# Splitting the last output tile into two column halves across the tensor, vector and sync engines, and reordering the sync engine's closing waits

A Trainium2 kernel in raw Bass, reviewed for correctness before it was run.

## The reference

~~~python
import numpy as np
import jax
import jax.numpy as jnp
def _softmax(x, axis=-1):
    return jax.nn.softmax(x, axis=axis)
def _gelu(x):
    return jax.nn.gelu(x, approximate=True)
def _silu(x):
    return jax.nn.silu(x)
def _sigmoid(x):
    return jax.nn.sigmoid(x)
def _layernorm(x, axis=-1, eps=1e-05):
    m = jnp.mean(x, axis=axis, keepdims=True)
    v = jnp.var(x, axis=axis, keepdims=True)
    return (x - m) / jnp.sqrt(v + eps)
def _scatter_add(tgt, idx, src, axis=0):
    return tgt.at[idx].add(src)
def _segment_sum(src, seg, n):
    return jax.ops.segment_sum(src, seg, n)
kernel_name = 'mk_xattn_ffn_d1_seqx_r4_1e1269'
def setup_inputs(seed: int=0):
    np.random.seed(seed)
    _w = jnp.asarray
    def _rec_inputs():
        import jax
        import jax.numpy as jnp
        _rk = jax.random.key(seed)
        x = 0.01048 + 0.1018 * jax.random.normal(jax.random.fold_in(_rk, 1), (4, 512, 512), jnp.float32)
        _lenS = 512 - jax.random.randint(jax.random.fold_in(_rk, 7), (4,), 0, max(1, 512 // 4) + 1, jnp.int32)
        _lenS2 = 512 - jax.random.randint(jax.random.fold_in(_rk, 8), (4,), 0, max(1, 512 // 4) + 1, jnp.int32)
        _ctx_512P = jax.random.normal(jax.random.fold_in(_rk, 11), (4, 16, 128), jnp.float32)
        _ctx_512c = jax.random.dirichlet(jax.random.fold_in(_rk, 511), 0.3 * jnp.ones((16,), jnp.float32), (4, 512))
        _ctx_512t = jnp.einsum('bsk,bkd->bsd', _ctx_512c, _ctx_512P)
        _ctx_512t = _ctx_512t * jax.lax.rsqrt(jnp.mean(jnp.square(_ctx_512t)) + 1e-12) * 0.953939
        ctx_512 = -0.000292821 + 1.00034 * (_ctx_512t + 0.3 * jax.random.normal(jax.random.fold_in(_rk, 611), (4, 512, 128), jnp.float32))
        return (x, ctx_512)
    x, ctx_512 = _rec_inputs()
    def _L0_xattn_setup():
        import jax, jax.numpy as jnp
        import numpy as np
        LRELU_ALPHA = 0.2
        MASK_VAL = -10000000000.0
        B, N, F_IN = (4, 512, 128)
        H, F_OUT = (8, 64)
        F_HID = H * F_OUT
        def gat_layer(x, adj, W, a_self, a_neigh, b):
            feat = jnp.einsum('nf,hfo->hno', x, W)
            attn_self = jnp.einsum('hno,ho->hn', feat, a_self)
            attn_neigh = jnp.einsum('hno,ho->hn', feat, a_neigh)
            e = attn_self[:, :, None] + attn_neigh[:, None, :]
            e = jax.nn.leaky_relu(e, LRELU_ALPHA)
            e = e + MASK_VAL * (1.0 - adj)[None, :, :]
            alpha = jax.nn.softmax(e, axis=-1)
            out = jnp.einsum('hnm,hmo->hno', alpha, feat) + b[:, None, :]
            out = jnp.transpose(out, (1, 0, 2)).reshape(out.shape[1], -1)
            return jax.nn.elu(out)
        key = jax.random.key(seed)
        ks = jax.random.split(key, 10)
        feats = jax.random.normal(ks[0], (B, N, F_IN), dtype=jnp.float32)
        a = (jax.random.uniform(ks[1], (B, N, N)) < 0.01).astype(jnp.float32)
        adj = jnp.maximum(a, jnp.eye(N, dtype=jnp.float32)[None])
        s0 = 1.0 / np.sqrt(F_IN)
        s1 = 1.0 / np.sqrt(F_HID)
        return {'feats': feats, 'adj': adj, 'W0': jax.random.normal(ks[2], (H, F_IN, F_OUT), dtype=jnp.float32) * s0, 'a_self0': jax.random.normal(ks[3], (H, F_OUT), dtype=jnp.float32) * 0.1, 'a_neigh0': jax.random.normal(ks[4], (H, F_OUT), dtype=jnp.float32) * 0.1, 'b0': jnp.zeros((H, F_OUT), dtype=jnp.float32), 'W1': jax.random.normal(ks[5], (H, F_HID, F_OUT), dtype=jnp.float32) * s1, 'a_self1': jax.random.normal(ks[6], (H, F_OUT), dtype=jnp.float32) * 0.1, 'a_neigh1': jax.random.normal(ks[7], (H, F_OUT), dtype=jnp.float32) * 0.1, 'b1': jnp.zeros((H, F_OUT), dtype=jnp.float32)}
    _L0_xattn_all = _L0_xattn_setup()
    _L0_xattn_in = {k: v for k, v in _L0_xattn_all.items() if k in ('W0', 'a_self0', 'a_neigh0', 'b0', 'W1', 'a_self1', 'a_neigh1', 'b1')}
    del _L0_xattn_all
    def _L0_ffn_setup():
        import jax, jax.numpy as jnp
        import numpy as np
        NUM_EXPERTS = 4
        key = jax.random.key(seed)
        k1, k2, k3 = jax.random.split(key, 3)
        B, N, H = (8, 512, 512)
        E = NUM_EXPERTS
        I = H * 4 // E
        x = jax.random.normal(k1, (B, N, H), dtype=jnp.float32)
        gate_up_proj = jax.random.normal(k2, (E, H, 2 * I), dtype=jnp.float32) * 0.02
        down_proj = jax.random.normal(k3, (E, I, H), dtype=jnp.float32) * 0.02
        return {'x': x, 'gate_up_proj': gate_up_proj, 'down_proj': down_proj}
    _L0_ffn_all = _L0_ffn_setup()
    _L0_ffn_in = {k: v for k, v in _L0_ffn_all.items() if k in ('gate_up_proj', 'down_proj')}
    del _L0_ffn_all
    return {'x': x, 'ctx_512': ctx_512, 'L0_xattn_W0': _L0_xattn_in['W0'], 'L0_xattn_a_self0': _L0_xattn_in['a_self0'], 'L0_xattn_a_neigh0': _L0_xattn_in['a_neigh0'], 'L0_xattn_b0': _L0_xattn_in['b0'], 'L0_xattn_W1': _L0_xattn_in['W1'], 'L0_xattn_a_self1': _L0_xattn_in['a_self1'], 'L0_xattn_a_neigh1': _L0_xattn_in['a_neigh1'], 'L0_xattn_b1': _L0_xattn_in['b1'], 'L0_ffn_gate_up_proj': _L0_ffn_in['gate_up_proj'], 'L0_ffn_down_proj': _L0_ffn_in['down_proj']}
def reference(x, ctx_512, L0_xattn_W0, L0_xattn_a_self0, L0_xattn_a_neigh0, L0_xattn_b0, L0_xattn_W1, L0_xattn_a_self1, L0_xattn_a_neigh1, L0_xattn_b1, L0_ffn_gate_up_proj, L0_ffn_down_proj):
    import jax
    import jax.numpy as jnp
    def _L0_xattn_ref(feats, adj, W0, a_self0, a_neigh0, b0, W1, a_self1, a_neigh1, b1):
        import jax, jax.numpy as jnp
        import numpy as np
        LRELU_ALPHA = 0.2
        MASK_VAL = -10000000000.0
        B, N, F_IN = (4, 512, 128)
        H, F_OUT = (8, 64)
        F_HID = H * F_OUT
        def gat_layer(x, adj, W, a_self, a_neigh, b):
            feat = jnp.einsum('nf,hfo->hno', x, W)
            attn_self = jnp.einsum('hno,ho->hn', feat, a_self)
            attn_neigh = jnp.einsum('hno,ho->hn', feat, a_neigh)
            e = attn_self[:, :, None] + attn_neigh[:, None, :]
            e = jax.nn.leaky_relu(e, LRELU_ALPHA)
            e = e + MASK_VAL * (1.0 - adj)[None, :, :]
            alpha = jax.nn.softmax(e, axis=-1)
            out = jnp.einsum('hnm,hmo->hno', alpha, feat) + b[:, None, :]
            out = jnp.transpose(out, (1, 0, 2)).reshape(out.shape[1], -1)
            return jax.nn.elu(out)
        def per_graph(x, a):
            h = gat_layer(x, a, W0, a_self0, a_neigh0, b0)
            return gat_layer(h, a, W1, a_self1, a_neigh1, b1)
        return jax.vmap(per_graph)(feats, adj)
    def _L0_ffn_ref(x, gate_up_proj, down_proj):
        import jax, jax.numpy as jnp
        import numpy as np
        NUM_EXPERTS = 4
        B, N, H = x.shape
        E, _, two_I = gate_up_proj.shape
        I = two_I // 2
        G = N // E
        x4 = x.reshape(B, G, E, H)
        gu = jnp.einsum('bgeh,ehd->bged', x4, gate_up_proj)
        gate, up = (gu[..., :I], gu[..., I:])
        inter = jax.nn.silu(gate) * up
        out = jnp.einsum('bgei,eih->bgeh', inter, down_proj)
        return out.reshape(B, N, H)
    x = x + _L0_xattn_ref(ctx_512, _layernorm(x, axis=-1), L0_xattn_W0, L0_xattn_a_self0, L0_xattn_a_neigh0, L0_xattn_b0, L0_xattn_W1, L0_xattn_a_self1, L0_xattn_a_neigh1, L0_xattn_b1)
    x = x + _L0_ffn_ref(_layernorm(x, axis=-1), L0_ffn_gate_up_proj, L0_ffn_down_proj)
    return x
_drawn_inputs = setup_inputs
def setup_inputs(seed=0):
    import zlib
    import numpy as np
    out = dict(_drawn_inputs(seed))
    spreads = {'L0_xattn_b0': (0.0, 0.1), 'L0_xattn_b1': (0.0, 0.1)}
    factors = {}
    for name, (base, spread) in spreads.items():
        noise = np.random.default_rng([zlib.crc32(name.encode()), seed]).standard_normal(out[name].shape)
        drawn = base * np.exp(spread * noise) if base else spread * noise
        out[name] = jnp.asarray(drawn.astype(out[name].dtype))
    for name, factor in factors.items():
        out[name] = (out[name] * factor).astype(out[name].dtype)
    return out
~~~

## The kernel before

This version passed the check below.

Parts that the change does not touch are left out, as marked.

~~~python
from contextlib import ExitStack
import concourse.bass as bass
from concourse import mybir
F32 = mybir.dt.float32
F32R = mybir.dt.float32r
BF16 = mybir.dt.bfloat16
I32 = mybir.dt.int32
U32 = mybir.dt.uint32
ALU = mybir.AluOpType
ACT = mybir.ActivationFunctionType
AX = mybir.AxisListType
RMAX = bass.bass_isa.ReduceOp.max
RSUM = bass.bass_isa.ReduceOp.add
P = 128
RING = 9
HEXP = 4
YB = 3
WARM = 8
HI, LO = 0, 1
TERMS = ((HI, HI), (HI, LO), (LO, HI))
LN_EPS = 1e-5
MASK = 1e10
ROUNDINGS = 2.0 ** -20
UNDERFLOW = 110.0
GENERAL_SIGNALS = (
# ... lines 26 to 33 left out
class General:
# ... lines 35 to 44 left out
    def chunk_no(self, b, layer, c):
        return b * (1 + self.KC) + layer + c
    def sync(self, sp):
        t, s, d, B, E, KC, H = self.t, self.s, self.dram, self.B, self.E, self.KC, self.H
        flat = lambda v: v.rearrange("h o -> (h o)").partition_broadcast(P)
# ... lines 50 to 74 left out
        with sp.Fori(0, E) as e:
            sp.wait_ge(s["out_stored"], 1 + e * 16)
            sp.sem_inc(s["sp_waited"], 1)
            sp.wait_ge(s["down"], 1 + e * B)
# ... lines 79 to 83 left out
            sp.sem_inc(s["sp_waited"], 1)
            sp.dma_start(rows[e], t["x"][:, :, :]).then_inc(s["out_stored"], 16)
        sp.wait_ge(s["out_stored"], 1 + 16 * E)
    def gpsimd(self, pool):
        t, s, B, E, nc = self.t, self.s, self.B, self.E, self.nc
# ... lines 89 to 153 left out
    def vector(self, dve):
# ... lines 155 to 159 left out
        with dve.Fori(0, B) as b:
# ... lines 161 to 164 left out
            dve.wait_ge(s["adj"], 1 + b * E + E)
            nc.vector.tensor_scalar(mask, mask, -1.0, 1.0, ALU.mult, ALU.add).then_inc(s["one_minus"], 1)
            dve.wait_ge(s["one_minus"], 1 + b + 1)
            nc.vector.tensor_scalar(mask, mask, -MASK, None, ALU.mult).then_inc(s["mask"], 1)
            dve.wait_ge(s["mask"], 1 + b + 1)
            for layer in range(2):
# ... lines 171 to 187 left out
                with dve.Fori(0, H) as h:
# ... lines 189 to 193 left out
                    for e in range(E):
# ... lines 195 to 213 left out
                        nc.vector.scalar_tensor_tensor(t["att"][:, e, cols], bank[4][:, 0:FO], t["row"][:, 3:4],
                                                       t["bias"][:, cols], ALU.mult, ALU.add).then_inc(s["att"], 1)
                n = self.layer_no(b, layer)
                dve.wait_ge(s["att_exp"], 1 + n + 1)
# ... lines 218 to 223 left out
            dve.wait_ge(s["elu"], 1 + b * 2 + 2)
            nc.vector.tensor_tensor(every(t["x"]), every(t["x"]), every(t["att"]), ALU.add).then_inc(s["x2"], 1)
        with dve.Fori(0, E) as g:
            def free():
# ... lines 228 to 239 left out
            for b in range(B):
                dve.wait_ge(s["down"], 1 + g * B + (b + 1))
                nc.vector.tensor_tensor(t["x"][:, b, :], t["x"][:, b, :], bank[3][:, :], ALU.add)\
                    .then_inc(s["out"], 1)
    def tensor(self, pe):
        t, s, B, E, KC, H, FO, DI = self.t, self.s, self.B, self.E, self.KC, self.H, self.FO, self.DI
        nc, bank = self.nc, self.bank
# ... lines 247 to 318 left out
def build(nc, x, ctx, W0, a_self0, a_neigh0, b0, W1, a_self1, a_neigh1, b1, gate_up, down, out,
          ctx_t, W0_t, W1_t, b0_t, b1_t, gate_up_t, down_t):
    B, N, D = x.shape
    F_IN = ctx.shape[2]
    H, _, FO = W0.shape
    E = gate_up.shape[0]
    KC = D // P
    DI = down.shape[1]
# ... lines 327 to 331 left out
    y_table = [nc.dram_tensor(f"y_table{b}", [N, D], F32).ap() for b in range(B)]
    f_table = [nc.dram_tensor(f"f_table{b}", [N, 1], U32).ap() for b in range(B)]
    y_rows = [table.rearrange("(g t) d -> t g d", t=E) for table in y_table]
    f_rows = [table.rearrange("(g e) o -> g (e o)", e=E) for table in f_table]
    with ExitStack() as stack:
        def sem(name):
            return stack.enter_context(nc.semaphore(name))
        def sb_in(where):
            return lambda name, shape, dt=F32: where.enter_context(nc.sbuf_tensor(name, shape, dt))
# ... lines 341 to 391 left out
        BEFORE_WIDE = B * E * D + 4 * KC * D
        BEFORE_CTX = BEFORE_WIDE + 2 * KC * D + 4 * RING * D
# ... lines 394 to 440 left out
        bank = [stack.enter_context(nc.psum_tensor(f"bank{i}", [P, 512], F32)) for i in range(8)]
        Z_BANK = (0, 1, 2, 3, 4, 5, 6, 1, 4, 7, 6, 0, 4, 6, 3, 7)
        Y_BANK = (7, 0, 2, 3, 5, 1, 2, 3, 7, 5, 0, 1, 2, 6, 5, 0)
        XN_BANK = (4, 3, 3, 3, 2, 5, 3, 4, 4, 5, 1, 2, 6, 4, 3, 0)
        GATE_BANK = (4, 7, 5, 6, 2, 5, 2, 3, 3, 2, 7, 4, 6, 3, 3, 7)
        UP_BANK = (1, 2, 0, 0, 6, 0, 6, 0, 0, 6, 2, 0, 5, 6, 0, 1)
        IN_BANK = (6, 1, 1, 3)
        DOWN_BANK = (4, 7, 1, 7, 4, 7, 5, 1, 7, 1, 4, 2, 5, 4, 6, 3)
        SURE_BANK = 0
# ... lines 450 to 510 left out
        sure_counted = sem("sure_counted")
        flag_made = sem("flag_made")
        W1_v = W1.rearrange("h (c p) o -> p c h o", p=P)
        GU_v = gate_up.rearrange("e (k p) d -> e p k d", p=P)
        DN_v = down.rearrange("e (i p) d -> e p i d", p=P)
        FIRST_KINDS = (("G", 0), ("G", 1), ("G", 2), ("G", 3), ("D", 0), ("D", 1))
        KINDS = (("G", 0), ("G", 1), ("D", 0), ("G", 2), ("G", 3), ("D", 1))
        PER_E = len(KINDS)
        def kind_of(r):
            return (KINDS if r >= PER_E else FIRST_KINDS)[r % PER_E]
        def gu_ring(e, c):
            return PER_E * e + (KINDS if e else FIRST_KINDS).index(("G", c))
        def dn_ring(e, j):
            return PER_E * e + (KINDS if e else FIRST_KINDS).index(("D", j))
        R_LO_DVE = (1, 3, 5, 6, 7, 8, 11, 15, 19, 20, 23)
        H_LO_DVE = (0, 1, 2, 3, 9, 10, 14, 15)
        IN_LO_DVE = (4, 5, 6, 7, 8, 9, 10, 11)
        BELOW_DVE = (0, 2)
        def wait_r_lo(engine, r):
            if r in R_LO_DVE:
                engine.wait_ge(r_lo_dve, R_LO_DVE.index(r) + 1)
            else:
                engine.wait_ge(r_lo, r + 1 - sum(g < r for g in R_LO_DVE))
        def wait_h_lo(engine, n):
            if n in H_LO_DVE:
                engine.wait_ge(h_lo, H_LO_DVE.index(n) + 1)
            else:
                engine.wait_ge(h_lo_pool, n + 1 - sum(g < n for g in H_LO_DVE))
        def wait_in_lo(engine, n):
            if n in IN_LO_DVE:
                engine.wait_ge(in_lo_dve, IN_LO_DVE.index(n) + 1)
            else:
                engine.wait_ge(in_lo, n - KC + 1 - sum(g < n for g in IN_LO_DVE))
        gen_sems = {name: sem("gen_" + name) for name in GENERAL_SIGNALS}
        general = General(nc, gen, gen_sems, bank, dict(
            x=x_rows, ctx=ctx_rows, W0=W0, a_self0=a_self0, a_neigh0=a_neigh0, b0=b0, W1=W1_v, a_self1=a_self1,
            a_neigh1=a_neigh1, b1=b1, gate_up=GU_v, down=DN_v, out=out), (B, N, D, F_IN, H, FO, E, KC, DI))
        def unless_sure(engine, program):
            engine.wait_ge(flag_made, 1)
            n_sure = engine.value_load(flag[0:1, 0:1])
            with engine.If(n_sure < B * N):
                engine.wait_ge(out_stored, 16 * B * E)
                program(engine)
        def unless_sure_hinted(engine, program, mark):
            engine.wait_ge(flag_made, 1)
            n_sure = engine.value_load(flag[0:1, 0:1])
            name = f"general_{nc.next_id()}"
            engine.br_lt(n_sure, B * N, on_true=name + "_run", on_false=name + "_end").branch_hint(mark)
            with nc.body(name + "_run", valid_engines=[engine.engine]):
                engine.wait_ge(out_stored, 16 * B * E)
                program(engine)
                engine.br(name + "_end")
            nc.switch_bb(name + "_end")
        block = stack.enter_context(nc.Block(no_gpsimd_drain=True))
        @block.sync
        def _(sp):
            def load_ctx(b):
                sp.dma_start(ctxT[:, b, :], ctx_t[b]).then_inc(ctx_loaded[b], 16)
            def load_b1(_):
                sp.dma_start(b1_rows[:, :], b1_t).then_inc(b1_loaded, 16)
            def load_w(f):
                sp.dma_start(wide_raw[:, 2 * f - 2:2 * f, LO, :], W1_t[f - 1]).then_inc(w_loaded[f], 16)
            def load_x(b):
                sp.dma_start(x_sb[:, b, :, :], x_rows[b]).then_inc(x_loaded[b], 16)
            def load_r(r):
                if r >= RING:
                    e, (kind, c) = (r - RING) // PER_E, kind_of(r - RING)
                    if kind == "G":
                        sp.wait_ge(up_done, KC * e + (c + 1 if e else KC))
                    elif c == 0 and e:
                        sp.wait_ge(in_read, (KC - 1) * (e - 1) + 2)
                    else:
                        sp.wait_ge(down_done, B * (e + 1))
                kind, c = kind_of(r)
                src = gate_up_t[r // PER_E, c] if kind == "G" else down_t[r // PER_E, c]
                sp.dma_start(ring_raw[:, r % RING, LO, :], src).then_inc(ring_loaded[r % RING], 16)
            def store_y(n):
                sp.wait_ge(y_made, n + 1)
                sp.dma_start(y_rows[n // E][n % E], val[:, n % E, :]).then_inc(y_stored[n % E], 16)
            def store_f(b):
                sp.wait_ge(f_made, E * (b + 1))
                sp.dma_start(f_rows[b], f_row[:, b, :]).then_inc(f_stored[b], 16)
            def store_out(e, b):
                sp.wait_ge(out_made, B * e + b + 1)
                sp.dma_start(out_rows[b, e], x_sb[:, b, e, :]).then_inc(out_stored, 16)
            def again_ctx():
                for t in range(E):
                    sp.wait_ge(y_stored[t], 16 * B)
                sp.dma_start(val[:, :, :].rearrange("p b (t f) -> p b t f", t=E),
                             ctx_rows.rearrange("b g t f -> g b t f")).then_inc(again_loaded, 16)
            def again_w():
                sp.wait_ge(small_made, 1)
                sp.wait_ge(y_made, B * E)
                sp.dma_start(val[:, 0:2, :], W1_t[0]).then_inc(again_loaded, 16)
                sp.dma_start(val[:, 2:4, :], W1_t[1]).then_inc(again_loaded, 16)
                sp.dma_start(yexp[:, 0, :], W0_t).then_inc(again_loaded, 16)
                for j, a in enumerate((a_self0, a_neigh0, a_self1, a_neigh1)):
                    sp.dma_start(a_abs[:, j, :], a).then_inc(again_loaded, 16)
            def again_x(b):
                if b == 0:
                    sp.wait_ge(small_made, 6)
                else:
                    sp.wait_ge(xstat_made, E * b)
                sp.dma_start(val[:, :, :], x_rows[b]).then_inc(again_loaded, 16)
# ... lines 615 to 653 left out
            store_y(15)
            store_out(0, 0)
            again_ctx()
            load_r(9)
            load_r(10)
            load_r(11)
            store_out(0, 1)
            load_r(12)
            again_w()
            load_r(18)
            load_r(13)
            load_r(15)
            store_out(0, 2)
            store_out(0, 3)
            again_x(0)
            load_r(14)
            load_r(17)
            load_r(19)
            load_r(16)
            store_out(1, 0)
            load_r(20)
            again_x(1)
            store_out(1, 1)
            again_x(2)
            load_r(21)
            load_r(22)
            again_x(3)
            store_out(1, 2)
            store_out(1, 3)
            store_out(2, 0)
            load_r(23)
            store_out(2, 1)
            store_out(2, 2)
            store_out(2, 3)
            store_out(3, 0)
            store_out(3, 1)
            store_out(3, 2)
            store_out(3, 3)
            unless_sure(sp, general.sync)
            sp.wait_ge(out_stored, 16 * B * E)
        @block.gpsimd
        def _(pool):
            nc.gpsimd.memset(ones_bf[:, :], 1.0).then_inc(consts_made, 1)
            nc.gpsimd.memset(hexp[:, 0, :], 1.0).then_inc(consts_made, 1)
            nc.gpsimd.memset(ones[:, :], 1.0).then_inc(consts_made, 1)
            nc.gpsimd.memset(ident[:, :], 0.0).then_inc(consts_made, 1)
            nc.gpsimd.memset(minus_one[:, :], -1.0).then_inc(consts_made, 1)
            nc.gpsimd.memset(rowmax[:, :], 0.0).then_inc(consts_made, 1)
            nc.gpsimd.memset(minus_half[:, :], -0.5).then_inc(consts_made, 1)
            pool.wait_ge(consts_made, 7)
            nc.gpsimd.affine_select(out=ident[:, :], in_=ident[:, :], compare_op=ALU.not_equal, fill=1.0, base=0,
                                    pattern=[[-1, P]], channel_multiplier=1).then_inc(consts_made, 1)
            def r_low(r):
                pool.wait_ge(r_hi, r + 1)
                nc.gpsimd.tensor_tensor(ring[:, r % RING, LO, :], ring_raw[:, r % RING, LO, :],
                                        ring[:, r % RING, HI, :].bitcast(F32), ALU.subtract).then_inc(r_lo, 1)
            def h_low(b, c):
                n = KC * b + c
                pool.wait_ge(h_hi, n + 1)
                nc.gpsimd.tensor_tensor(hT[:, b % 2, c, LO, :], hexp[:, n % HEXP, :],
                                        hT[:, b % 2, c, HI, :].bitcast(F32), ALU.subtract).then_inc(h_lo_pool, 1)
            def follow(b, e):
                pool.wait_ge(f_stored[b], 16)
# ... lines 717 to 722 left out
            def gather(b, e):
# ... lines 724 to 729 left out
                nc.gpsimd.indirect_dma_start(
                    out=x_sb[:, b, e, :], out_offset=None, in_=y_table[b][:, :],
                    in_offset=bass.IndirectOffsetOnAxis(ap=ff_row[:, b, e:e + 1], axis=0),
                    compute_op=ALU.add).then_inc(gathered[b][e % 2], 16)
            def x2_inverse(e, b):
                last = b + 1 if e == 0 else b + 2
# ... lines 736 to 738 left out
            def inner_low(e, c):
                n = KC * e + c
                pool.wait_ge(in_hi, n + 1)
                nc.gpsimd.tensor_tensor(inner_parts[:, c, LO, :], sil[:, c, :],
                                        inner_parts[:, c, HI, :].bitcast(F32), ALU.subtract).then_inc(in_lo, 1)
            def x_inverse():
                pool.wait_ge(xmv_made, B * E + 1)
# ... lines 746 to 821 left out
        def _(act):
# ... lines 823 to 826 left out
            def r_high(r):
                act.wait_ge(ring_loaded[r % RING], 16 * (r // RING + 1))
                nc.scalar.copy(ring[:, r % RING, HI, :], ring_raw[:, r % RING, LO, :]).then_inc(r_hi, 1)
            def h_exp_of(b, c):
                n = KC * b + c
# ... lines 832 to 888 left out
            def first_inner_high(b):
# ... lines 890 to 892 left out
                if b >= 2:
                    act.wait_ge(down_done, b - 1)
                nc.scalar.copy(first_parts[:, b % 2, :, HI, :],
                               bank[IN_BANK[b]][:, :].rearrange("p (c g) -> p c g", c=KC)).then_inc(in_hi, 1)
# ... lines 897 to 905 left out
            def inner_high(e, c):
# ... lines 907 to 912 left out
                else:
                    act.wait_ge(down_done, B * e)
                nc.scalar.copy(inner_parts[:, c, HI, :], sil[:, c, :]).then_inc(in_hi, 1)
            act.dma_start(W0_f[:, :], W0_t).then_inc(w_loaded[0], 16)
            act.dma_start(b0_col[:, :], b0_t).then_inc(b0_loaded, 16)
# ... lines 918 to 1090 left out
        def _(dve):
# ... lines 1092 to 1097 left out
            def r_low(r):
                dve.wait_ge(r_hi, r + 1)
                nc.vector.tensor_tensor(ring[:, r % RING, LO, :], ring_raw[:, r % RING, LO, :],
                                        ring[:, r % RING, HI, :].bitcast(F32), ALU.subtract).then_inc(r_lo_dve, 1)
            def h_below(b, c):
                n = KC * b + c
# ... lines 1104 to 1106 left out
            def h_value(b, c):
                n = KC * b + c
                if n in BELOW_DVE:
                    dve.wait_ge(h_neg, BELOW_DVE.index(n) + 1)
                    nc.vector.scalar_tensor_tensor(hexp[:, n % HEXP, :], bank[Z_BANK[n]][:, :], b0_col[:, c:c + 1],
                                                   hexp[:, n % HEXP, :], ALU.add, ALU.max).then_inc(h_made, 1)
                else:
                    before = n - sum(g < n for g in BELOW_DVE)
# ... lines 1115 to 1120 left out
            def h_low(b, c):
# ... lines 1122 to 1127 left out
                else:
                    nc.vector.tensor_tensor(hT[:, b % 2, c, LO, :], hexp[:, n % HEXP, :],
                                            hT[:, b % 2, c, HI, :].bitcast(F32), ALU.subtract).then_inc(h_lo, 1)
            def y_value(n):
                dve.wait_ge(y_exp, n + 1)
# ... lines 1133 to 1136 left out
            def find_top(b, e):
                if e == 0:
                    dve.wait_ge(x_loaded[b], 16)
                nc.vector.max(top8[:, b, e, :], x_sb[:, b, e, :]).then_inc(top_found, 1)
            def find_row(b, e):
                dve.wait_ge(top_found, E * b + e + 1)
                nc.vector.max_index(found[:, b, e, :], top8[:, b, e, :], x_sb[:, b, e, :]).then_inc(row_found, 1)
            def rows(b):
                dve.wait_ge(row_found, E * (b + 1))
# ... lines 1146 to 1148 left out
            def x2_stats(e, b):
                dve.wait_ge(gathered[b][e % 2], 16 * (e // 2 + 1))
                nc.vector.bn_stats(x2stat[:, e, b, :], x_sb[:, b, e, :]).then_inc(x2stat_made, 1)
            def x2_moments(e, b):
                dve.wait_ge(x2stat_made, B * e + b + 1)
# ... lines 1154 to 1157 left out
            def normalize(e, b):
                dve.wait_ge(rstd_made, b + 1 if e == 0 else B + 2 * (e - 1) + b // 2 + 1)
                if e > 0:
                    dve.wait_ge(xn_turned, B * (e - 1) + b + 1)
                nc.vector.tensor_scalar(xn[:, b, :], x_sb[:, b, e, :], x2mv[:, e, b, 0:1], rstd[:, e, b:b + 1],
                                        ALU.subtract, ALU.mult).then_inc(xn_made, 1)
            def turned_low(e, b):
                n = B * e + b
                dve.wait_ge(xnT_hi, n + 1)
                turned = bank[XN_BANK[n]][:, :].rearrange("p (k g) -> p k g", k=KC)
                parts = first_xnT[:, b % 2, :, :, :] if e == 0 else xnT[:, (e - 1) % 2, :, :, b * P:(b + 1) * P]
                nc.vector.tensor_tensor(parts[:, :, LO, :], turned, parts[:, :, HI, :].bitcast(F32), ALU.subtract)\
                    .then_inc(xnT_lo, 1)
            def first_inner(b):
# ... lines 1172 to 1175 left out
            def first_inner_low(b):
                dve.wait_ge(in_hi, b + 1)
                nc.vector.tensor_tensor(first_parts[:, b % 2, :, LO, :],
                                        bank[IN_BANK[b]][:, :].rearrange("p (c g) -> p c g", c=KC),
                                        first_parts[:, b % 2, :, HI, :].bitcast(F32), ALU.subtract)\
                    .then_inc(first_in_lo, 1)
            def inner(e, c):
                n = KC * e + c
                dve.wait_ge(silu_made, n + 1)
                dve.wait_ge(up_done, n + 1)
                nc.vector.tensor_tensor(sil[:, c, :], bank[UP_BANK[n]][:, :], sil[:, c, :], ALU.mult)\
                    .then_inc(in_made, 1)
            def inner_low(e, c):
                n = KC * e + c
                dve.wait_ge(in_hi, n + 1)
                nc.vector.tensor_tensor(inner_parts[:, c, LO, :], sil[:, c, :],
                                        inner_parts[:, c, HI, :].bitcast(F32), ALU.subtract).then_inc(in_lo_dve, 1)
            def output(e, b):
                n = B * e + b
                dve.wait_ge(down_done, n + 1)
                dve.wait_ge(xn_made, n + 1)
                nc.vector.scalar_tensor_tensor(x_sb[:, b, e, :], x_sb[:, b, e, :], 1.0, bank[DOWN_BANK[n]][:, :],
                                               ALU.subtract, ALU.add).then_inc(out_made, 1)
            def ctx_maximum():
                dve.wait_ge(again_loaded, 16)
                dve.wait_ge(consts_made, 8)
                nc.vector.tensor_reduce(rowmax[:, 0:1], val[:, :, :], AX.XY, ALU.max, apply_absolute_value=True)\
                    .then_inc(small_made, 1)
            def small_maxima():
                dve.wait_ge(again_loaded, 16 * 8)
                nc.vector.tensor_reduce(rowsum[:, 0:1], yexp[:, 0, :], AX.X, ALU.max, apply_absolute_value=True)\
                    .then_inc(small_made, 1)
                nc.vector.tensor_reduce(rowsum[:, 1:1 + KC], val[:, :, :], AX.X, ALU.max, apply_absolute_value=True)\
                    .then_inc(small_made, 1)
                for layer in range(2):
                    nc.vector.tensor_reduce(rowmax[0:H, 1 + layer:2 + layer], a_abs[:, 2 * layer:2 * layer + 2, :],
                                            AX.XY, ALU.add, apply_absolute_value=True).then_inc(small_made, 1)
                nc.vector.tensor_reduce(rowmax[:, 3:4], b0_col[:, :], AX.X, ALU.max,
                                        apply_absolute_value=True).then_inc(small_made, 1)
            def x_stats(b, e):
                dve.wait_ge(again_loaded, 16 * (9 + b))
                if b == 0 and e == 0:
                    dve.wait_ge(x2mv_made, 2 * B * E)
                nc.vector.bn_stats(xstat[:, b, e, :], val[:, e, :]).then_inc(xstat_made, 1)
            def x_moments():
# ... lines 1221 to 1223 left out
                dve.wait_ge(xmv_made, B * E)
                nc.vector.tensor_scalar(xveps[:, :], xmv[:, :, 1], LN_EPS, None, ALU.add).then_inc(xmv_made, 1)
            def check_rows():
                steps = [0]
# ... lines 1228 to 1232 left out
                step(nc.vector.tensor_tensor(bound[:, 0:1], allmax[:, 0:1], allsum[:, 0:1], ALU.mult))
                step(nc.vector.tensor_reduce(colsum[:, :], allsum[:, 1:1 + KC], AX.X, ALU.add))
                step(nc.vector.tensor_tensor(bound[:, 1:2], bound[:, 0:1], allmax[:, 1:2], ALU.mult))
                step(nc.vector.scalar_tensor_tensor(bound[:, 2:3], bound[:, 0:1], 1.0, allmax[:, 3:4],
                                                    ALU.add, ALU.add))
                step(nc.vector.tensor_tensor(bound[:, 3:4], bound[:, 2:3], colsum[:, :], ALU.mult))
                step(nc.vector.tensor_tensor(bound[:, 4:5], bound[:, 3:4], allmax[:, 2:3], ALU.mult))
# ... lines 1240 to 1248 left out
                step(nc.vector.scalar_tensor_tensor(sure[:, :], lead[:, :], bound[:, 5:6], gap[:, :], ALU.add,
                                                    ALU.is_lt))
                nc.vector.tensor_reduce(sure_n[:, :], sure[:, :], AX.X, ALU.add).then_inc(sure_made, 1)
            def count_flag():
                dve.wait_ge(sure_counted, 1)
                nc.vector.tensor_copy(flag[:, :], bank[SURE_BANK][0:1, 0:1]).then_inc(flag_made, 1)
            mark = dve.mark_branch_hint_location()
            h_below(0, 0)
# ... lines 1257 to 1436 left out
            turned_low(3, 3)
            output(1, 2)
            x_stats(1, 0)
            x_stats(1, 1)
            r_low(19)
            inner_low(2, 0)
            output(1, 3)
            x_stats(1, 2)
            x_stats(1, 3)
# ... lines 1446 to 1455 left out
            x_stats(3, 0)
            x_stats(3, 1)
            output(2, 0)
            output(2, 1)
            inner(3, 0)
            output(2, 2)
            x_stats(3, 2)
            x_stats(3, 3)
            x_moments()
            inner(3, 1)
            r_low(23)
            inner(3, 2)
            inner(3, 3)
            output(2, 3)
            check_rows()
            output(3, 0)
            output(3, 1)
            output(3, 2)
            output(3, 3)
            count_flag()
            unless_sure_hinted(dve, general.vector, mark)
        @block.tensor
        def _(pe):
            def layer0(b, c):
                n = KC * b + c
                if c == 0:
                    pe.wait_ge(ctx_loaded[b], 16)
                if n == 0:
                    pe.wait_ge(w_loaded[0], 16)
                nc.tensor.matmul(bank[Z_BANK[n]][:, :], W0_f[:, c * P:(c + 1) * P], ctxT[:, b, :],
                                 start=True, stop=True).then_inc(h_done, 1)
            def layer1_part(n, c):
                b, t = n // E, n % E
                if c == 0:
                    pe.wait_ge(y_seeded, n + 1)
                for j, (w, v) in enumerate(TERMS):
                    last = nc.tensor.matmul(bank[Y_BANK[n]][:, :], hT[:, b % 2, c, w, t * P:(t + 1) * P],
                                            W1p[:, c, v, :], start=False, stop=(c == KC - 1 and j == 2),
                                            skip_group_check=True)
                if c == KC - 1:
# ... lines 1496 to 1499 left out
            def turn_xn(e, b):
                n = B * e + b
                pe.wait_ge(xn_made, n + 1)
                for k in range(KC):
                    last = nc.tensor.transpose(bank[XN_BANK[n]][:, k * P:(k + 1) * P], xn[:, b, k * P:(k + 1) * P],
                                               ident[:, :])
                last.then_inc(xn_turned, 1)
            def first_half(b, half, done):
                pe.wait_ge(xnT_lo, b + 1)
                if b == 0:
                    for c in range(KC):
                        wait_r_lo(pe, c)
                for k in range(KC):
                    for j, (w, v) in enumerate(TERMS):
                        last = nc.tensor.matmul(bank[(UP_BANK if half else GATE_BANK)[b]][:, :],
                                                first_xnT[:, b % 2, k, w, :],
                                                ring[:, 0:KC, v, (half * KC + k) * P:(half * KC + k + 1) * P],
# ... lines 1517 to 1528 left out
            def first_down(b):
                pe.wait_ge(first_in_lo, b + 1)
                for i in range(KC):
                    r = dn_ring(0, i // 2)
                    if b == 0 and i % 2 == 0:
                        wait_r_lo(pe, r)
                    for j, (w, v) in enumerate(TERMS):
                        last = nc.tensor.matmul(bank[DOWN_BANK[b]][:, :], first_parts[:, b % 2, i, w, :],
                                                ring[:, r % RING, v, (i % 2) * D:(i % 2 + 1) * D],
                                                start=(i == 0 and j == 0), stop=(i == KC - 1 and j == 2))
                last.then_inc(down_done, 1)
            def expert_half(e, c, half, done):
                r = gu_ring(e, c)
                if c == 0:
                    pe.wait_ge(xnT_lo, B * (e + 1))
                wait_r_lo(pe, r)
                for k in range(KC):
                    col = (half * KC + k) * P
                    for j, (w, v) in enumerate(TERMS):
                        last = nc.tensor.matmul(bank[(UP_BANK if half else GATE_BANK)[KC * e + c]][:, :],
                                                ring[:, r % RING, w, col:col + P], xnT[:, (e - 1) % 2, k, v, :],
                                                start=(k == 0 and j == 0), stop=(k == KC - 1 and j == 2))
                last.then_inc(done, 1)
            def gate(e, c):
                expert_half(e, c, 0, gate_done)
            def up(e, c):
                expert_half(e, c, 1, up_done)
            def project_down(e, i, b):
                r = dn_ring(e, i // 2)
                for j, (w, v) in enumerate(TERMS):
                    last = nc.tensor.matmul(bank[DOWN_BANK[B * e + b]][:, :], inner_parts[:, i, w, b * P:(b + 1) * P],
                                            ring[:, r % RING, v, (i % 2) * D:(i % 2 + 1) * D],
                                            start=(i == 0 and j == 0), stop=(i == KC - 1 and j == 2))
                return last
            def down_of(e, i):
                wait_r_lo(pe, dn_ring(e, i // 2))
                wait_in_lo(pe, KC * e + i)
                for b in range(B):
                    last = project_down(e, i, b)
                last.then_inc(in_read, 1)
            def last_down(e, b):
                wait_r_lo(pe, dn_ring(e, 1))
                wait_in_lo(pe, KC * e + KC - 1)
                project_down(e, KC - 1, b).then_inc(down_done, 1)
            def count_sure():
                pe.wait_ge(sure_made, 1)
                nc.tensor.matmul(bank[SURE_BANK][0:1, 0:1], sure_n[:, 0:1], ones[:, 0:1], start=True, stop=True)\
                    .then_inc(sure_counted, 1)
            mark = pe.mark_branch_hint_location()
            pe.wait_ge(consts_made, 3)
            warm = hexp[:, 0, :].bitcast(BF16)
            for k in range(WARM):
                nc.tensor.matmul(bank[k % 8][:, :], ones_bf[:, :], warm[:, 0:512], start=True, stop=True)\
                    .then_inc(warm_done, 1)
            pe.wait_ge(consts_made, 8)
            layer0(0, 0)
            layer0(0, 1)
            layer0(0, 2)
            layer0(0, 3)
            layer0(1, 0)
            layer0(1, 1)
            layer0(1, 2)
            pe.wait_ge(h_made, 2)
# ... lines 1592 to 1727 left out
            turn_xn(1, 2)
            pe.wait_ge(out_made, 1)
            turn_xn(1, 3)
            pe.wait_ge(in_made, 3)
# ... lines 1732 to 1745 left out
            up(1, 1)
            pe.wait_ge(out_made, 2)
            first_down(3)
            pe.wait_ge(silu_made, 5)
# ... lines 1750 to 1755 left out
            gate(1, 3)
            pe.wait_ge(out_made, 3)
            turn_xn(2, 2)
            pe.wait_ge(in_made, 6)
# ... lines 1760 to 1762 left out
            pe.wait_ge(xnT_lo, 9)
            pe.wait_ge(out_made, 4)
            pe.wait_ge(xnT_lo, 10)
            pe.wait_ge(xnT_lo, 11)
# ... lines 1767 to 1780 left out
            gate(2, 1)
            pe.wait_ge(out_made, 5)
            turn_xn(3, 1)
            pe.wait_ge(xnT_lo, 13)
# ... lines 1785 to 1788 left out
            turn_xn(3, 3)
            pe.wait_ge(out_made, 6)
            gate(2, 2)
            pe.wait_ge(silu_made, 10)
# ... lines 1793 to 1800 left out
            up(2, 3)
            pe.wait_ge(out_made, 7)
            up(3, 0)
            pe.wait_ge(silu_made, 11)
            pe.wait_ge(out_made, 8)
            pe.wait_ge(silu_made, 12)
            pe.wait_ge(in_made, 11)
            down_of(2, 0)
            down_of(2, 1)
            down_of(2, 2)
            last_down(2, 0)
            last_down(2, 1)
            last_down(2, 2)
            pe.wait_ge(silu_made, 13)
            up(3, 1)
            pe.wait_ge(silu_made, 14)
            gate(3, 2)
            last_down(2, 3)
            pe.wait_ge(in_made, 12)
            up(3, 2)
            pe.wait_ge(out_made, 9)
            gate(3, 3)
            pe.wait_ge(out_made, 10)
            up(3, 3)
            pe.wait_ge(in_made, 13)
            pe.wait_ge(out_made, 11)
            pe.wait_ge(in_made, 14)
            pe.wait_ge(silu_made, 15)
            down_of(3, 0)
            down_of(3, 1)
            down_of(3, 2)
            last_down(3, 0)
            last_down(3, 1)
            last_down(3, 2)
            pe.wait_ge(in_made, 15)
            count_sure()
            last_down(3, 3)
            unless_sure_hinted(pe, general.tensor, mark)
_INS = ['x', 'ctx_512', 'L0_xattn_W0', 'L0_xattn_a_self0', 'L0_xattn_a_neigh0', 'L0_xattn_b0', 'L0_xattn_W1',
        'L0_xattn_a_self1', 'L0_xattn_a_neigh1', 'L0_xattn_b1', 'L0_ffn_gate_up_proj', 'L0_ffn_down_proj']
def _layouts(np, inputs):
    ctx, W0, W1 = (np.asarray(inputs[n]) for n in ('ctx_512', 'L0_xattn_W0', 'L0_xattn_W1'))
    gate_up, down = (np.asarray(inputs[n]) for n in ('L0_ffn_gate_up_proj', 'L0_ffn_down_proj'))
    b0, b1 = (np.asarray(inputs[n]) for n in ('L0_xattn_b0', 'L0_xattn_b1'))
    B, N, F = ctx.shape
    E, D, _ = gate_up.shape
    C = D // P
    return dict(
        ctx_t=np.ascontiguousarray(ctx.reshape(B, P, N // P, F).transpose(0, 3, 2, 1).reshape(B, F, N)),
        W0_t=np.ascontiguousarray(W0.transpose(1, 0, 2).reshape(F, D)),
        W1_t=np.ascontiguousarray(W1.transpose(1, 0, 2).reshape(2, 2, P, D).transpose(0, 2, 1, 3)),
        b0_t=np.ascontiguousarray(b0.reshape(C, P).T),
        b1_t=np.ascontiguousarray(np.broadcast_to(b1.reshape(1, D), (P, D))),
        gate_up_t=np.ascontiguousarray(gate_up.reshape(E, C, P, 2, C, P).transpose(0, 4, 2, 3, 1, 5)
                                       .reshape(E, C, P, 2 * D)),
        down_t=np.ascontiguousarray(down.reshape(E, 2, 2, P, D).transpose(0, 1, 3, 2, 4).reshape(E, 2, P, 2 * D)))
def kernel(**inputs):
# ... lines 1858 to 1860 left out
    from concourse.bass_utils import run_bass_kernel_spmd as _run
    nc = _bacc.Bacc("TRN2", target_bir_lowering=False, num_devices=1)
    arrays, args = {}, []
    for name in _INS:
        a = _np.ascontiguousarray(inputs[name])
        arrays[f"in_{name}"] = a
        args.append(nc.dram_tensor(f"in_{name}", a.shape, _mybir.dt.from_np(a.dtype), kind="ExternalInput").ap())
    shape = inputs['x'].shape
    args.append(nc.dram_tensor("out_0", shape, _mybir.dt.float32, kind="ExternalOutput").ap())
    host = _layouts(_np, inputs)
    for name, a in host.items():
        arrays[f"in_{name}"] = a
        args.append(nc.dram_tensor(f"in_{name}", a.shape, _mybir.dt.from_np(a.dtype), kind="ExternalInput").ap())
# ... lines 1874 to 1877 left out
~~~

## The change

The tail of the kernel is a serial chain: the last down projection, the last residual add, the last store, then the flag check. The change cuts tile (3, 3) into two 256-column halves, so that the vector engine can finish the first half while the tensor engine accumulates the second, and the first half's store starts earlier. `out_stored` now counts `STORES = B * E + 1` transfers. The sync engine loads the flag before its final wait on the stores, so that load is hidden behind the DMA.

~~~diff
--- before.py
+++ after.py
@@ -544,21 +544,23 @@
         gen_sems = {name: sem("gen_" + name) for name in GENERAL_SIGNALS}
         general = General(nc, gen, gen_sems, bank, dict(
             x=x_rows, ctx=ctx_rows, W0=W0, a_self0=a_self0, a_neigh0=a_neigh0, b0=b0, W1=W1_v, a_self1=a_self1,
             a_neigh1=a_neigh1, b1=b1, gate_up=GU_v, down=DN_v, out=out), (B, N, D, F_IN, H, FO, E, KC, DI))
+        HALF = D // 2
+        STORES = B * E + 1
         def unless_sure(engine, program):
             engine.wait_ge(flag_made, 1)
             n_sure = engine.value_load(flag[0:1, 0:1])
             with engine.If(n_sure < B * N):
-                engine.wait_ge(out_stored, 16 * B * E)
+                engine.wait_ge(out_stored, 16 * STORES)
                 program(engine)
         def unless_sure_hinted(engine, program, mark):
             engine.wait_ge(flag_made, 1)
             n_sure = engine.value_load(flag[0:1, 0:1])
             name = f"general_{nc.next_id()}"
             engine.br_lt(n_sure, B * N, on_true=name + "_run", on_false=name + "_end").branch_hint(mark)
             with nc.body(name + "_run", valid_engines=[engine.engine]):
-                engine.wait_ge(out_stored, 16 * B * E)
+                engine.wait_ge(out_stored, 16 * STORES)
                 program(engine)
                 engine.br(name + "_end")
             nc.switch_bb(name + "_end")
         block = stack.enter_context(nc.Block(no_gpsimd_drain=True))
@@ -592,8 +594,12 @@
                 sp.dma_start(f_rows[b], f_row[:, b, :]).then_inc(f_stored[b], 16)
             def store_out(e, b):
                 sp.wait_ge(out_made, B * e + b + 1)
                 sp.dma_start(out_rows[b, e], x_sb[:, b, e, :]).then_inc(out_stored, 16)
+            def store_half(e, b, half):
+                cols = slice(half * HALF, (half + 1) * HALF)
+                sp.wait_ge(out_made, B * e + b + 1 + half)
+                sp.dma_start(out_rows[b, e][:, cols], x_sb[:, b, e, cols]).then_inc(out_stored, 16)
             def again_ctx():
                 for t in range(E):
                     sp.wait_ge(y_stored[t], 16 * B)
                 sp.dma_start(val[:, :, :].rearrange("p b (t f) -> p b t f", t=E),
@@ -687,11 +693,15 @@
             store_out(2, 3)
             store_out(3, 0)
             store_out(3, 1)
             store_out(3, 2)
-            store_out(3, 3)
-            unless_sure(sp, general.sync)
-            sp.wait_ge(out_stored, 16 * B * E)
+            store_half(3, 3, 0)
+            store_half(3, 3, 1)
+            sp.wait_ge(flag_made, 1)
+            n_sure = sp.value_load(flag[0:1, 0:1])
+            sp.wait_ge(out_stored, 16 * STORES)
+            with sp.If(n_sure < B * N):
+                general.sync(sp)
         @block.gpsimd
         def _(pool):
             nc.gpsimd.memset(ones_bf[:, :], 1.0).then_inc(consts_made, 1)
             nc.gpsimd.memset(hexp[:, 0, :], 1.0).then_inc(consts_made, 1)
@@ -1195,8 +1205,16 @@
                 dve.wait_ge(down_done, n + 1)
                 dve.wait_ge(xn_made, n + 1)
                 nc.vector.scalar_tensor_tensor(x_sb[:, b, e, :], x_sb[:, b, e, :], 1.0, bank[DOWN_BANK[n]][:, :],
                                                ALU.subtract, ALU.add).then_inc(out_made, 1)
+            def output_half(e, b, half):
+                n = B * e + b
+                cols = slice(half * HALF, (half + 1) * HALF)
+                dve.wait_ge(down_done, n + 1 + half)
+                dve.wait_ge(xn_made, n + 1)
+                nc.vector.scalar_tensor_tensor(x_sb[:, b, e, cols], x_sb[:, b, e, cols], 1.0,
+                                               bank[DOWN_BANK[n]][:, cols], ALU.subtract, ALU.add)\
+                    .then_inc(out_made, 1)
             def ctx_maximum():
                 dve.wait_ge(again_loaded, 16)
                 dve.wait_ge(consts_made, 8)
                 nc.vector.tensor_reduce(rowmax[:, 0:1], val[:, :, :], AX.XY, ALU.max, apply_absolute_value=True)\
@@ -1470,9 +1488,10 @@
             check_rows()
             output(3, 0)
             output(3, 1)
             output(3, 2)
-            output(3, 3)
+            output_half(3, 3, 0)
+            output_half(3, 3, 1)
             count_flag()
             unless_sure_hinted(dve, general.vector, mark)
         @block.tensor
         def _(pe):
@@ -1569,8 +1588,16 @@
             def last_down(e, b):
                 wait_r_lo(pe, dn_ring(e, 1))
                 wait_in_lo(pe, KC * e + KC - 1)
                 project_down(e, KC - 1, b).then_inc(down_done, 1)
+            def last_down_half(e, b, half):
+                i, r, cols = KC - 1, dn_ring(e, 1), slice(half * HALF, (half + 1) * HALF)
+                for j, (w, v) in enumerate(TERMS):
+                    last = nc.tensor.matmul(bank[DOWN_BANK[B * e + b]][:, cols],
+                                            inner_parts[:, i, w, b * P:(b + 1) * P],
+                                            ring[:, r % RING, v, (i % 2) * D:(i % 2 + 1) * D][:, cols],
+                                            start=False, stop=(half == 1 and j == 2))
+                last.then_inc(down_done, 1)
             def count_sure():
                 pe.wait_ge(sure_made, 1)
                 nc.tensor.matmul(bank[SURE_BANK][0:1, 0:1], sure_n[:, 0:1], ones[:, 0:1], start=True, stop=True)\
                     .then_inc(sure_counted, 1)
@@ -1833,9 +1860,10 @@
             last_down(3, 1)
             last_down(3, 2)
             pe.wait_ge(in_made, 15)
             count_sure()
-            last_down(3, 3)
+            last_down_half(3, 3, 0)
+            last_down_half(3, 3, 1)
             unless_sure_hinted(pe, general.tensor, mark)
 _INS = ['x', 'ctx_512', 'L0_xattn_W0', 'L0_xattn_a_self0', 'L0_xattn_a_neigh0', 'L0_xattn_b0', 'L0_xattn_W1',
         'L0_xattn_a_self1', 'L0_xattn_a_neigh1', 'L0_xattn_b1', 'L0_ffn_gate_up_proj', 'L0_ffn_down_proj']
 def _layouts(np, inputs):
~~~

## The check

The check is the build for the chip, then a run in the instruction-level simulator with its race detector on. The run must end, and the outputs must be finite and agree with the reference within bounds. The ways it can end:

A. it passes
B. a data race: two accesses to the same memory (SBUF, PSUM or DRAM) that nothing orders, a PSUM bank conflict among them
C. a semaphore race: a wait that different increments can meet, or an increment or clear that is not ordered with a wait and can change what the wait sees
D. deadlock or hang: instructions wait on each other for ever, whether the build finds the cycle, the simulator stops, or the run times out
E. NaN or inf turns up in an output or on the way
F. wrong values: finite, but they differ from the reference by more than the check allows
G. a read of memory that was never written or still holds another tile's data, or an access out of bounds
H. the build refuses the kernel: no space, an operand or instruction that the hardware rules do not allow, or a check of the builder such as low-precision accumulation
I. the chip stops the program with an error

## The review, before the run

**PSUM bank of the last tile (least trusted).** `DOWN_BANK[15]` is bank 3.
- The tensor engine issues `last_down_half(3, 3, 0)`, three matmuls into columns 0:256 of all 128 partitions. The third raises `down_done` to 16.
- It goes straight on to `last_down_half(3, 3, 1)`, three more matmuls into columns 256:512 of the same bank. There is no wait between the two calls.
- The vector engine's `output_half(3, 3, 0)` waits for `down_done` >= 15 + 1 + 0 = 16, then reads `bank[DOWN_BANK[n]][:, cols]` for columns 0:256.
- Nothing orders that read against the second half's writes. `down_done` 17 gates only the second read, and no `out_made` wait stands before the second group of matmuls.

The columns are disjoint, so the bytes do not overlap, but bank and partitions are the same. The Trainium skill's PSUM page says a TensorE write and a VectorE access to one bank and quadrant collide even at different columns, and must be ordered by bank. The old code had one `down_done` increment after the whole tile, so its read came after every write to bank 3.

Timing could keep the two apart. After `sure_made` the vector engine still has three 512-column adds, about 0.66 µs each, while the tensor engine has a tiny count and six 256-column matmuls. But outputs (3, 0) to (3, 2) wait on the same tensor engine, so the queues may run close together. A detector that goes by semaphore order would not credit such luck.

**Accumulation state.** `down_of(3, 0)` starts the group over all 512 columns, so every column's written bit is set. Both halves use `start=False` and add correctly. The only `stop` comes at the end of half 1, so half 0 is read with the group formally open. Hardware allows a synchronised partial read, but a group check could object. This is a smaller doubt.

**Operands.** `last_down_half` drops `wait_r_lo` and `wait_in_lo`. The same engine passed both for the same `r` and `n` in `last_down(3, 0)`, so they hold. The slice `(i % 2) * D:(i % 2 + 1) * D` with i = 3 matches `project_down`, and `[:, cols]` takes the right 256 columns.

**`down_done`.** Fifteen whole-tile increments precede it, then 16 and 17. Earlier waiters ask for at most 12 in the code shown, or for their own tile's count. Safe.

**`out_made`.** Fifteen outputs, then 16 and 17. `store_half` waits for `B * e + b + 1 + half`, which is 16 and 17. Safe.

**`x_sb` and DRAM.** The DMA of half 0 reads columns 0:256 while the vector engine writes 256:512. The two DRAM destinations are also disjoint column ranges. Safe.

**`out_stored`.** Fifteen whole stores plus two halves give 17 × 16 = 272 = `16 * STORES`. Both helper functions and the sync engine use the new total. Only the full total is waited for, so completion order does not matter.

**Sync tail.** `flag_made` comes from `count_flag()`, whose chain (`sure_made`, `sure_counted`) does not depend on the stores. The store wait now precedes the `If`, so it covers both paths and the general program still starts after all stores. No cycle.

**Flag count.** `count_sure` writes bank 0 after `in_made` 15, which is the reader of `UP_BANK[14]` = 0. Unchanged and safe.

**Numerics.** Each column receives the same twelve products in the same order, so the values match if the accesses are ordered.

The bank 3 gap can be closed with the halves in different banks, or with the first read placed after the second half's matmuls.

Chances: A 0.26, B 0.61, C 0.02, D 0.02, E 0.01, F 0.02, G 0.02, H 0.03, I 0.01.

Forecast: B.

## The result

The version failed with a data race.

~~~text
PsumBankConflict: PSUM bank conflict (core 0): DVE READ(bank3) and the earlier PE WRITE(bank3) both use PSUM bank 3, partitions 0-31, and nothing orders them: the earlier instruction is PE instruction #876 and engine DVE is only synchronized with PE instructions through #873. Two engines may not access one 2048-byte PSUM bank within the same 32-partition quadrant at the same time, reads included and whether or not their bytes overlap (here partitions 0-127 on PE and 0-127 on DVE): the bank is one single-ported RAM per partition and the hardware does not arbitrate. On trn2 the NEFF runs to completion and NRT reports TRAINIUM_NC_ERROR_TYPE_PSUM_COLLISION (NRT_EXEC_COMPLETED_WITH_ERR, code 1004), a colliding read can return corrupted data and a colliding Activation or DVE write is mostly dropped; measured for every pairing of a PE write, an Activation read or write and a DVE read or write in one block, clean across quadrants and across banks. Order the two with a semaphore wait, or put them on different banks. (neuron-cc's scheduler fences such pairs, in a pass concourse does not run; Tile serializes the accesses to each PSUM bank.)
Prior Instruction I-3640 :  PE Matmult out=[dt.float32@bank3_set+256:[[512, 128], [1, 256]]] in=[dt.float32r@ring_set+11008:[[18432, 128], [1, 256]], dt.float32r@wide_set+3968:[[4096, 128], [1, 128]]] start_tensor_calc=False stop_tensor_calc=True tile_size=(128, 128) tile_position=(0, 0)  update:S[down_done]++1
Current Instruction I-1932 : DVE TensorScalarPtr wait:S[xn_made]>=16 out=[dt.float32@x_sb_set+7680:[[8192, 128], [1, 256]]] in=[dt.float32@x_sb_set+7680:[[8192, 128], [1, 256]], 1, dt.float32@bank3_set:[[512, 128], [1, 256]]] op0=AluOpType.subtract reverse0=False op1=AluOpType.add reverse1=False apply_transpose=False is_tensor_scalar_addr=False is_scalar_tensor_tensor=True is_tensor_tensor_scan=False negate_second_output=False  update:S[out_made]++1
~~~

## The repair

A later version passed the same check. Against the failing version:

~~~diff
--- before.py
+++ after.py
@@ -1203,19 +1203,19 @@
             def output(e, b):
                 n = B * e + b
                 dve.wait_ge(down_done, n + 1)
                 dve.wait_ge(xn_made, n + 1)
                 nc.vector.scalar_tensor_tensor(x_sb[:, b, e, :], x_sb[:, b, e, :], 1.0, bank[DOWN_BANK[n]][:, :],
                                                ALU.subtract, ALU.add).then_inc(out_made, 1)
             def output_half(e, b, half):
                 n = B * e + b
                 cols = slice(half * HALF, (half + 1) * HALF)
-                dve.wait_ge(down_done, n + 1 + half)
+                dve.wait_ge(down_done, n + 1)
                 dve.wait_ge(xn_made, n + 1)
                 nc.vector.scalar_tensor_tensor(x_sb[:, b, e, cols], x_sb[:, b, e, cols], 1.0,
                                                bank[DOWN_BANK[n]][:, cols], ALU.subtract, ALU.add)\
                     .then_inc(out_made, 1)
             def ctx_maximum():
                 dve.wait_ge(again_loaded, 16)
                 dve.wait_ge(consts_made, 8)
                 nc.vector.tensor_reduce(rowmax[:, 0:1], val[:, :, :], AX.XY, ALU.max, apply_absolute_value=True)\
                     .then_inc(small_made, 1)
@@ -1583,26 +1583,18 @@
                 wait_r_lo(pe, dn_ring(e, i // 2))
                 wait_in_lo(pe, KC * e + i)
                 for b in range(B):
                     last = project_down(e, i, b)
                 last.then_inc(in_read, 1)
             def last_down(e, b):
                 wait_r_lo(pe, dn_ring(e, 1))
                 wait_in_lo(pe, KC * e + KC - 1)
                 project_down(e, KC - 1, b).then_inc(down_done, 1)
-            def last_down_half(e, b, half):
-                i, r, cols = KC - 1, dn_ring(e, 1), slice(half * HALF, (half + 1) * HALF)
-                for j, (w, v) in enumerate(TERMS):
-                    last = nc.tensor.matmul(bank[DOWN_BANK[B * e + b]][:, cols],
-                                            inner_parts[:, i, w, b * P:(b + 1) * P],
-                                            ring[:, r % RING, v, (i % 2) * D:(i % 2 + 1) * D][:, cols],
-                                            start=False, stop=(half == 1 and j == 2))
-                last.then_inc(down_done, 1)
             def count_sure():
                 pe.wait_ge(sure_made, 1)
                 nc.tensor.matmul(bank[SURE_BANK][0:1, 0:1], sure_n[:, 0:1], ones[:, 0:1], start=True, stop=True)\
                     .then_inc(sure_counted, 1)
             mark = pe.mark_branch_hint_location()
             pe.wait_ge(consts_made, 3)
             warm = hexp[:, 0, :].bitcast(BF16)
             for k in range(WARM):
                 nc.tensor.matmul(bank[k % 8][:, :], ones_bf[:, :], warm[:, 0:512], start=True, stop=True)\
@@ -1855,20 +1847,19 @@
             pe.wait_ge(silu_made, 15)
             down_of(3, 0)
             down_of(3, 1)
             down_of(3, 2)
             last_down(3, 0)
             last_down(3, 1)
             last_down(3, 2)
             pe.wait_ge(in_made, 15)
             count_sure()
-            last_down_half(3, 3, 0)
-            last_down_half(3, 3, 1)
+            last_down(3, 3)
             unless_sure_hinted(pe, general.tensor, mark)
 _INS = ['x', 'ctx_512', 'L0_xattn_W0', 'L0_xattn_a_self0', 'L0_xattn_a_neigh0', 'L0_xattn_b0', 'L0_xattn_W1',
         'L0_xattn_a_self1', 'L0_xattn_a_neigh1', 'L0_xattn_b1', 'L0_ffn_gate_up_proj', 'L0_ffn_down_proj']
 def _layouts(np, inputs):
     ctx, W0, W1 = (np.asarray(inputs[n]) for n in ('ctx_512', 'L0_xattn_W0', 'L0_xattn_W1'))
     gate_up, down = (np.asarray(inputs[n]) for n in ('L0_ffn_gate_up_proj', 'L0_ffn_down_proj'))
     b0, b1 = (np.asarray(inputs[n]) for n in ('L0_xattn_b0', 'L0_xattn_b1'))
     B, N, F = ctx.shape
     E, D, _ = gate_up.shape
~~~

## Which parts matter

Each of these was run through the same check:

- only the part of the repair at lines 1212 to 1212 (from `dve.wait_ge(down_done, n + 1 + half)`) of the failing version: failed with a data race, as before
- only the part of the repair at lines 1864 to 1865 (from `last_down_half(3, 3, 0)`) of the failing version: deadlocked ("DeadlockException: Deadlock detected! / simulate(): machine quiescent with 5 timeline(s) still parked — deadlock: /   core 0 I-1080: parked on SemWait { wait: SyncWait { sync_type: semaphore, id: 198, ant_name: Some("flag_made"), wait_mode: sem_ge_imm, wait_value: Some(1), wait_reg: None }, receive_overhead_ns: 4 }")
- the repair without its part at lines 1212 to 1212 (from `dve.wait_ge(down_done, n + 1 + half)`) of the failing version: deadlocked ("DeadlockException: Deadlock detected! / simulate(): machine quiescent with 5 timeline(s) still parked — deadlock: /   core 0 I-1080: parked on SemWait { wait: SyncWait { sync_type: semaphore, id: 198, ant_name: Some("flag_made"), wait_mode: sem_ge_imm, wait_value: Some(1), wait_reg: None }, receive_overhead_ns: 4 }")
- the repair without its part at lines 1592 to 1599 (from `def last_down_half(e, b, half):`) of the failing version: passed the check

## Why

**The fault.** The last tile's bank is read by the vector engine while later matmuls into the same bank are still unordered with that read.

`DOWN_BANK[15]` is 3, so both halves of tile (3, 3) accumulate in bank 3. On the tensor engine the order is `last_down_half(3, 3, 0)` and then `last_down_half(3, 3, 1)`, with no wait in the function or between the calls. Each call issues three matmuls, one per entry of `TERMS`, and the third raises `down_done`.

Fifteen tiles come before, so half 0 raises `down_done` to 16 and half 1 raises it to 17. `output_half(3, 3, 0)` waits with `dve.wait_ge(down_done, n + 1 + half)`. With n = 15 and half = 0 that is 16, which is reached at the end of half 0.

The message gives the same count. The vector engine "is only synchronized with PE instructions through #873", and the conflicting write is #876, three matmuls later. That write goes to `bank3_set+256` and updates `down_done`, so it is the third matmul of half 1. #873 then fits the third matmul of half 0. The vector instruction reads 256 columns from the start of `bank3_set`. The bytes differ, but the bank and the partitions 0-127 are the same, and the rule is per bank and quadrant.

**The repair.** Two parts work together.

- The calls `last_down_half(3, 3, 0)` and `last_down_half(3, 3, 1)` become `last_down(3, 3)`. The sixteenth increment of `down_done` now sits on the final matmul of the whole tile.
- The wait becomes `dve.wait_ge(down_done, n + 1)`, which is 16 for both halves.

Every write to bank 3 for this tile therefore comes before either read. This cures the race and does not merely silence the check. The price is the overlap of the tensor and vector engines inside the last tile. The split adds and the split stores stay.

**What the part runs decide.**

- Line 1212 alone still raced. Both reads then wait for 16, which half 0 alone supplies, so half 1 is still unordered.
- The calls alone deadlocked. In code order the vector engine has `output_half(3, 3, 1)` before `count_flag()`. The tensor engine has `last_down(3, 3)` as its last increment of `down_done`, before `unless_sure_hinted`. `down_done` stops at 16, `output_half(3, 3, 1)` asks for 17, and `count_flag()` is never reached. The tool printed a timeline parked on `flag_made`, which in the code shown is raised by `count_flag()` alone. That the vector engine itself is parked at 17 follows from the code and is not printed.
- The repair without line 1212 deadlocked in the same way.
- The repair that keeps `def last_down_half` passed. Removing that function only clears dead code.

`STORES`, `store_half` and the new closing waits of the sync engine are unchanged in the version that passed, so they have no part in the fault.

**Not settled.** The message shows a missing order, not that the two accesses overlapped in simulated time. No run shows whether reading half 0 while its accumulation group had not yet been given `stop` would also have been refused. Putting the halves in different banks, or keeping the split matmuls and having both reads wait for 17, is not run.

## On a chip

Yes, whenever the read and the second half's matmuls coincide in time. The Trainium skill's PSUM page measured a TensorE write against a VectorE read of one bank and quadrant, at disjoint columns too: the run completes with status 1004 and the colliding read can return wrong data. Whether this kernel's timing would bring the two together on a chip is not shown.

## The review in hindsight

The review was right in both letter and place. The deciding step was to follow `down_done` with numbers: half 0 supplies 16, the first read asks for "15 + 1 + 0 = 16", and "`down_done` 17 gates only the second read". It then treated the bank rather than the columns as the thing to order, looking up `DOWN_BANK[15]` as bank 3 for both halves.

It also weighed whether timing might keep the two apart and set that aside, because a detector goes by semaphore order. The message confirms this with its synchronised-through count.

The second of its two remedies, placing the first read after the second half's matmuls, is the ordering that the repair adopted. Its smaller doubt about the open accumulation group remains untested by any run shown.

## What to carry to other kernels

When a tile is split by columns so that one engine can start on the first part early, check whether both parts still lie in one PSUM bank. Disjoint columns do not separate a matmul write from a vector read there. The failing read did wait on a semaphore, but at a count that the first part alone supplied, so check that the waits order the read against every matmul into that bank, the later part's included, or that the parts lie in different banks. When the number of increments on the producer side changes, change the consumer's wait values in the same edit: here either half of the repair alone failed, one with the race and the other with a deadlock.
